# A change to a kernel

A Trainium2 kernel in raw Bass. Each change is traced through the code before it is run; then its result is given, and at the end why.

## The inputs

From the reference program:

~~~python
kernel_name = 'mk_adaln_d1_jaxref_r8_02c83b'
~~~

The reference program's inputs, by name, type and shape:

~~~text
L0_attn_x: float32 [2, 512, 512]
L0_attn_wq: float32 [512, 4096]
L0_attn_wk: float32 [512, 1024]
L0_attn_wv: float32 [512, 1024]
L0_attn_wo: float32 [4096, 512]
L0_ffn_w12: float32 [1024, 512]
L0_ffn_b12: float32 [1024]
L0_ffn_w3: float32 [512, 512]
L0_ffn_b3: float32 [512]
L0_c: float32 [2, 512]
L0_wmod: float32 [512, 3072]
~~~

## The kernel

This version passes the check below. Parts that the changes do not touch are left out, as marked.

~~~python
import concourse.bass as bass
from concourse import mybir
from contextlib import ExitStack
import numpy as np
B, T, HID = 2, 512, 512
H, KV, HD = 32, 8, 128
FF = 512
P = 128
TT = T // P
KC = HID // P
REP = H // KV
STEPS = B * REP
# ... lines 13 to 18 left out
ROWS = sum(ROW_W)
# ... lines 20 to 22 left out
def adaln_block(nc, x, wq, wk, wv, wo, w12, b12, w3, b3, c, wmod, cos_t, sin_t, mask_t, ident_t, out):
    f32, f32r, i32 = mybir.dt.float32, mybir.dt.float32r, mybir.dt.int32
    ALU, ACT = mybir.AluOpType, mybir.ActivationFunctionType
    x_tiles = x.rearrange("b (i p) f -> p (b i) f", p=P)
# ... lines 27 to 32 left out
    w12_v = w12.rearrange("(m p) k -> p m k", p=P)
    w3_v = w3.rearrange("(n p) m -> p n m", p=P)
    st = ExitStack()
    with st:
        def sb(name, shape, dt=f32):
            return st.enter_context(nc.sbuf_tensor(name, shape, dt))
        def sem(name):
            return st.enter_context(nc.semaphore(name))
        cos_sb = sb("cos_sb", [P, T])
        sin_sb = sb("sin_sb", [P, T])
        mask_sb = sb("mask_sb", [P, T])
        ident = sb("ident", [P, P])
        acc = sb("acc", [P, B * TT, HID])
        wq_raw = sb("wq_raw", [P, KC, REP * HD])
        wk_raw = sb("wk_raw", [P, KC, HD])
        wv_raw = sb("wv_raw", [P, KC, HD])
        wo_raw = sb("wo_raw", [P, REP, HID])
# ... lines 50 to 62 left out
        probs = sb("probs", [P, 2, ROWS])
        q_tmp = sb("q_tmp", [P, 2, 2, T])
        k_tmp = sb("k_tmp", [P, 2, T])
        vT = sb("vT", [P, T])
# ... lines 67 to 69 left out
        mod = sb("mod", [P, 6 * KC, B])
        one_plus = sb("one_plus", [P, 2 * KC, B])
        gate_sign = sb("gate_sign", [P, 2 * KC, B])
        gate = sb("gate", [P, 2 * KC, B])
        b12T = sb("b12T", [P, 2 * FF // P])
        neg_b1 = sb("neg_b1", [P, FF // P])
        stats = sb("stats", [P, B * TT, 6])
        moments = sb("moments", [P, B * TT, 2])
# ... lines 78 to 83 stand in the diff
        row_sum = sb("row_sum", [P, 2, TT])
        row_inv = sb("row_inv", [P, 2, TT])
        def bank(name):
            return st.enter_context(nc.psum_tensor(name, [P, 512], f32))
        s_row1, s_row20, s_row3 = bank("s_row1"), bank("s_row20"), bank("s_row3")
        t_col0, t_col13 = bank("t_col0"), bank("t_col13")
        q_bank, x_bank, o_bank = bank("q_bank"), bank("x_bank"), bank("o_bank")
# ... lines 91 to 95 left out
        tables_in, x_in, c_in, wmod_in, wmod_b_in, b_in = (
            sem("tables_in"), [sem(f"x_in{b}") for b in range(B)], sem("c_in"), sem("wmod_in"),
            sem("wmod_b_in"), sem("b_in"))
        wq_in, wk_in, wv_in, wo_in = sem("wq_in"), sem("wk_in"), sem("wv_in"), sem("wo_in")
        wq_hi, wq_lo, wk_hi, wk_lo = sem("wq_hi"), sem("wq_lo"), sem("wk_hi"), sem("wk_lo")
        wv_hi, wv_lo, wo_hi, wo_lo = sem("wv_hi"), sem("wv_lo"), sem("wo_hi"), sem("wo_lo")
# ... lines 102 to 108 stand in the diff
            sem("k_proj"), sem("k_copied"), sem("k_cos"), sem("k_sin"), sem("k_sum"), sem("k_hi"), sem("k_lo"))
        v_proj, v_copied, v_turned, v_hi, v_lo = (
            sem("v_proj"), sem("v_copied"), sem("v_turned"), sem("v_hi"), sem("v_lo"))
        q_proj, q_copied, q_cos, q_sin, q_sum, q_hi, q_lo = (
            sem("q_proj"), sem("q_copied"), sem("q_cos"), sem("q_sin"), sem("q_sum"), sem("q_hi"), sem("q_lo"))
        scores_ready, rows_maxed, negmax_ready, exp_done = (
            sem("scores_ready"), sem("rows_maxed"), sem("negmax_ready"), sem("exp_done"))
        inv_ready, probs_normed = sem("inv_ready"), sem("probs_normed")
        pT_turned, pT_hi, pT_lo = sem("pT_turned"), sem("pT_hi"), sem("pT_lo")
        attn_done, attn_hi, attn_lo = sem("attn_done"), sem("attn_hi"), sem("attn_lo")
        wo_made, wo_added = sem("wo_made"), sem("wo_added")
# ... lines 120 to 129 stand in the diff
        h2T = attn
        k_flat = [k[:, :, :] for k in kT]
        v_flat = [v[:, :, :, :].rearrange("p b i d -> p b (i d)") for v in v_s]
        def x4_at(part, b, mc):
            if b == 1:
# ... lines 135 to 145 stand in the diff
                if per * g + off > 0:
                    eng.wait_ge(s, per * g + off)
            elif per + off > 0:
                eng.wait_ge(s, g * per + off)
            else:
# ... lines 151 to 160 stand in the diff
                return [w12T[s][:, u % KC, at:at + FF] for s in range(2)]
            return [w3T[s][:, u - 2 * KC, :] for s in range(2)]
        block = st.enter_context(nc.Block())
        @block.sync
        def _(sp):
            for b in range(B):
                sp.dma_start(acc[:, TT * b:TT * (b + 1), :], x_tiles[:, TT * b:TT * (b + 1), :]).then_inc(x_in[b], 16)
                if b == 0:
                    sp.dma_start(wmod_a[:, :, :], wmod_v[:, :, 0:2 * HID]).then_inc(wmod_in, 16)
            sp.dma_start(wk_raw[:, :, :], wk_v[:, :, 0:HD]).then_inc(wk_in, 16)
            sp.dma_start(wq_raw[:, :, :], wq_v[:, :, 0:REP * HD]).then_inc(wq_in, 16)
            sp.dma_start(wv_raw[:, :, :], wv_v[:, :, 0:HD]).then_inc(wv_in, 16)
# ... lines 173 to 175 left out
            sp.dma_start(wmod_a[:, :, :], wmod_v[:, :, 4 * HID:6 * HID]).then_inc(wmod_in, 16)
            sp.dma_start(wo_raw[:, :, :], wo_v[:, 0:REP, :]).then_inc(wo_in, 16)
            def next_weights(g):
                need(sp, wk_lo, 1, g, 1)
                sp.dma_start(wk_raw[:, :, :], wk_v[:, :, bass.ds((g + 1) * HD, HD)]).then_inc(wk_in, 16)
                need(sp, wq_lo, REP, g, REP)
                sp.dma_start(wq_raw[:, :, :], wq_v[:, :, bass.ds((g + 1) * (REP * HD), REP * HD)]).then_inc(wq_in, 16)
                need(sp, wv_lo, 1, g, 1)
                sp.dma_start(wv_raw[:, :, :], wv_v[:, :, bass.ds((g + 1) * HD, HD)]).then_inc(wv_in, 16)
                need(sp, wo_lo, REP, g, REP)
                sp.dma_start(wo_raw[:, :, :], wo_v[:, bass.ds((g + 1) * REP, REP), :]).then_inc(wo_in, 16)
            next_weights(0)
            with sp.Fori(1, KV - 1) as g:
# ... lines 189 to 205 stand in the diff
                sp.wait_ge(y_made, w + 1)
                sp.dma_start(out_tiles[:, w, :], acc[:, w, :]).then_inc(y_stored, 16)
            sp.wait_ge(y_stored, 16 * B * TT)
        @block.tensor
        def _(pe):
            def product(dst, lhs, rhs, chunks):
                todo = [(cc, a, b) for cc in chunks for a, b in PARTS]
                for k, (cc, a, b) in enumerate(todo):
                    last = pe.matmul(dst, lhs(a, cc), rhs(b, cc), start=(k == 0), stop=(k == len(todo) - 1))
                return last
# ... lines 216 to 264 left out
            def attend(g, j):
# ... lines 266 to 269 left out
                for k, cols in enumerate(((0,), (1, 3), (2,))):
                    need(pe, pT_lo, 3 * STEPS, g, 3 * j + k + 1)
                    for jj in cols:
                        for a, bb in PARTS:
                            last = pe.matmul(o_bank[:, jj * P:T], v_s[a][:, b, jj, :],
                                             pT[bb][:, COL_AT[jj]:COL_AT[jj] + COL_W[jj]],
                                             start=(jj == 0 and (a, bb) == PARTS[0]),
                                             stop=(jj == 2 and (a, bb) == PARTS[-1]))
                last.then_inc(attn_done, 1)
            def project_out(g, b, i, dst, g_off=0):
                need(pe, attn_lo, STEPS, g, STEPS * g_off + REP * (b + 1))
# ... lines 281 to 286 stand in the diff
                for j in range(STEPS):
                    scores(g, j)
                    if not (first and j == 0):
# ... lines 290 to 295 stand in the diff
                        else:
                            need(pe, v_lo, 2, g, 1)
# ... lines 298 to 309 left out
                    if j == 3:
                        if first:
                            pe.wait_ge(mod_read, 2)
                        else:
                            free_x_after_wo(g, 0)
                        project_v(g, 1, 1)
# ... lines 316 to 326 stand in the diff
                        free_x_after_wo(g, TT)
                        project_v(g, 0, 2)
                    if not (first and j == 0):
                        attend(g, j - 1)
                    if j in (1, 2) and not first:
                        free_x_after_wo(g, -TT + 2 * (j - 1) + 1)
# ... lines 333 to 346 stand in the diff
            modulation(wmod_a, 0, KC, x_bank)
            modulation(wmod_a[:, :, HID:2 * HID], KC, KC, x_bank)
# ... lines 349 to 367 left out
            group(0, first=True)
            with pe.Fori(1, KV - 1) as g:
# ... lines 370 to 426 stand in the diff
            def link(ins):
                chain[0] += 1
                ins.then_inc(dve_chain, 1)
                dve.wait_ge(dve_chain, chain[0])
            def cosine_k(g, m_off):
                need(dve, k_copied, 2, g, m_off + 1)
                nc.vector.tensor_tensor(k_tmp[:, 0, :], k_tmp[:, 0, :], cos_sb[:, :], ALU.mult).then_inc(k_cos, 1)
            def cosine_q(g, j):
                need(dve, q_copied, STEPS, g, j + 1)
                part = q_tmp[:, j % 2, 0, :]
                nc.vector.tensor_tensor(part, part, cos_sb[:, :], ALU.mult).then_inc(q_cos, 1)
# ... lines 438 to 469 left out
            def v_low(g, b, m_off):
                need(dve, v_hi, 2, g, m_off + 1)
                nc.vector.tensor_tensor(v_flat[1][:, b, :], x_bank[:, :], v_flat[0][:, b, :].bitcast(f32),
                                        ALU.subtract).then_inc(v_lo, 1)
            def add_out(g, w, w_off, first=False, src=None):
                src = x_bank if src is None else src
                need(dve, wo_made, STEPS, g, w_off + 1)
                if first:
                    nc.vector.tensor_copy(acc[:, w, :], src[:, :]).then_inc(wo_added, 1)
                else:
                    nc.vector.tensor_tensor(acc[:, w, :], src[:, :], acc[:, w, :], ALU.add).then_inc(wo_added, 1)
            def group(g, first=False, last=False):
                for j in range(STEPS):
                    maxima(g, j)
# ... lines 484 to 489 stand in the diff
                        add_out(g, TT + 2 * (j - 1), -TT + 2 * (j - 1))
                    if j in (5, 6):
                        add_out(g, 2 * (j - 5), 2 * (j - 5), first=first)
# ... lines 493 to 496 left out
                    if first and j == 2:
                        dve.wait_ge(mod_made, 4)
                        nc.vector.tensor_copy(mod[:, 2 * KC:6 * KC, :].rearrange("p m b -> p (m b)"),
                                              x_bank[:, 4 * KC:12 * KC]).then_inc(mod_read, 1)
# ... lines 501 to 503 left out
                        for a, m in enumerate((2, 5)):
                            src = mod[:, m * KC:(m + 1) * KC, :]
# ... lines 506 to 514 left out
                    if j in (1, 2) and not first:
                        add_out(g, TT + 2 * (j - 1) + 1, -TT + 2 * (j - 1) + 1)
                    if j in (5, 6):
                        add_out(g, 2 * (j - 5) + 1, 2 * (j - 5) + 1, first=first)
                    if j == 3:
# ... lines 520 to 539 stand in the diff
            nc.vector.tensor_tensor(c_silu[:, :, :], c_silu[:, :, :], cT[:, :, :], ALU.mult).then_inc(c_ready, 1)
# ... lines 541 to 548 stand in the diff
            def modulate_x(b):
                for k in range(KC):
# ... lines 551 to 554 left out
                    nc.vector.tensor_scalar(k_tmp[:, u % 2, :], ln_banks[b][k][:, :], one_plus[:, k, b:b + 1],
                                            mod[:, k, b:b + 1], ALU.mult, ALU.add).then_inc(h_ready, 1)
# ... lines 557 to 559 left out
            nc.vector.tensor_copy(mod[:, 0:2 * KC, :].rearrange("p m b -> p (m b)"),
                                  x_bank[:, 0:4 * KC]).then_inc(mod_read, 1)
# ... lines 562 to 569 left out
            group(0, first=True)
            with dve.Fori(1, KV - 1) as g:
# ... lines 572 to 649 stand in the diff
            def split_hi(dst, src, done):
                nc.scalar.activation(dst, src, ACT.Copy).then_inc(done, 1)
            def wq_high(g, h, g_off):
                need(act, wq_in, 16, g, 16 * (g_off + 1))
                need(act, q_proj, STEPS, g, STEPS * g_off - REP + h + 1)
                split_hi(wq_s[0][:, h, :, :], wq_raw[:, :, h * HD:(h + 1) * HD], wq_hi)
# ... lines 656 to 682 left out
            half = HD // 2
# ... lines 684 to 707 left out
            def v_high(g, b, m_off):
                need(act, attn_done, STEPS, g, REP * (m_off - 1))
                need(act, v_turned, 2, g, m_off + 1)
                split_hi(v_flat[0][:, b, :], x_bank[:, :], v_hi)
            def attn_high(g, j):
                need(act, attn_done, STEPS, g, j + 1)
# ... lines 714 to 719 stand in the diff
                        probs_high(g, j - 1)
                    exponents(g, j)
                    if not (last and j + 2 >= STEPS):
                        q_copy(g, j + 2)
                    if j == 1:
# ... lines 725 to 730 stand in the diff
                        k_copy(g, 2)
                    if j == 3:
                        v_copy(g, 1)
                    if j == 7 and not last:
                        v_copy(g, 2)
                    if not (first and j == 0):
# ... lines 737 to 742 stand in the diff
                        v_high(g, 0, 2)
                    if j == 1 and not last:
# ... lines 745 to 754 stand in the diff
            for dst, src in ((ident, ident_t), (cos_sb, cos_t), (sin_sb, sin_t), (mask_sb, mask_t)):
                act.dma_start(dst[:, :], src).then_inc(tables_in, 16)
            act.dma_start(b12T[:, :], b12.rearrange("(m p) -> p m", p=P), allow_slow_non_contiguous=True).then_inc(b_in, 16)
            act.wait_ge(c_in, 32)
            nc.scalar.activation(c_exp[:, :, :], cT[:, :, :], ACT.Exp, scale=-1.0).then_inc(c_exped, 1)
# ... lines 760 to 780 left out
            group(0, first=True)
            with act.Fori(1, KV - 1) as g:
# ... lines 783 to 818 stand in the diff
                nc.gpsimd.tensor_tensor(dst, src, hi.bitcast(f32), ALU.subtract).then_inc(done, 1)
            def wq_low(g, h, g_off):
                need(pool, wq_hi, REP, g, REP * g_off + h + 1)
                split_lo(wq_s[1][:, h, :, :], wq_raw[:, :, h * HD:(h + 1) * HD], wq_s[0][:, h, :, :], wq_lo)
# ... lines 823 to 851 left out
            def group(g, first=False, last=False):
                for j in range(STEPS):
# ... lines 854 to 860 left out
                        k_turn(g, 1)
                    if j == 4 and not last:
# ... lines 863 to 877 stand in the diff
                    wq_low(0, 0, 0)
                b, k = u // KC, u % KC
# ... lines 880 to 890 left out
            q_low(0, 1)
            group(0, first=True)
# ... lines 893 to 907 stand in the diff
    wavelen = 2.0 * np.pi / inv
    smooth = (orig_max / wavelen - lo_ff) / (hi_ff - lo_ff)
# ... lines 910 to 938 left out
~~~

## The check

Each version is built for the chip and then run in the instruction-level simulator with its race detector on. The run must end, and the outputs must be finite and agree with the reference within bounds. A version can fail by a data race, a semaphore race, a deadlock, NaN or inf, wrong values, a read of memory that it has not written, or a refusal by the build. The simulator fills memory that was never written with NaN and refuses most reads of bytes that still belong to an earlier tile.

## Change 1, to the kernel above

~~~diff
--- before.py
+++ after.py
@@ -78,6 +78,7 @@
         rstd = sb("rstd", [P, B * TT, 1])
         var_eps = sb("var_eps", [P, B * TT, 1])
         newton = sb("newton", [P, B * TT, 1])
+        shift = sb("shift", [P, B * TT, 1])
         wait_mark = sb("wait_mark", [P, 2, 3])
         row_max = sb("row_max", [P, 2, TT])
         neg_max = sb("neg_max", [P, 2, TT])
@@ -102,7 +103,7 @@
         dve_chain = sem("dve_chain")
         c_exped, c_ready, mod_made, mod_read, mod_ready = (
             sem("c_exped"), sem("c_ready"), sem("mod_made"), sem("mod_read"), sem("mod_ready"))
-        moments_ready = sem("moments_ready")
+        stats_made, moments_ready, norm_ready = sem("stats_made"), sem("moments_ready"), sem("norm_ready")
         x_normed, x_turned, h_ready, h_hi, h_lo = (
             sem("x_normed"), sem("x_turned"), sem("h_ready"), sem("h_hi"), sem("h_lo"))
         k_proj, k_copied, k_cos, k_sin, k_sum, k_hi, k_lo = (
@@ -120,10 +121,12 @@
         w12_in, w3_in, f_turned, f_hi, f_lo = sem("w12_in"), sem("w3_in"), sem("f_turned"), sem("f_hi"), sem("f_lo")
         gate_wide, gate_turned, gate_copied = sem("gate_wide"), sem("gate_turned"), sem("gate_copied")
         xr_in = [sem(f"xr_in{i}") for i in range(2)]
-        x_used, x1_normed, h2_turned, h2_ready, h2_hi, h2_lo = (
-            sem("x_used"), sem("x1_normed"), sem("h2_turned"), sem("h2_ready"), sem("h2_hi"), sem("h2_lo"))
-        b3_in, up_made, e_made, u_made, x4_made, x4_hi, x4_lo = (
-            sem("b3_in"), sem("up_made"), sem("e_made"), sem("u_made"), sem("x4_made"), sem("x4_hi"), sem("x4_lo"))
+        x_gated, x1_made, x1_normed, h2_turned, h2_ready, h2_hi, h2_lo = (
+            sem("x_gated"), sem("x1_made"), sem("x1_normed"), sem("h2_turned"), sem("h2_ready"), sem("h2_hi"),
+            sem("h2_lo"))
+        b3_in, gate_b3, x1_b3, up_made, e_made, x4_made, x4_hi, x4_lo = (
+            sem("b3_in"), sem("gate_b3"), sem("x1_b3"), sem("up_made"), sem("e_made"), sem("x4_made"), sem("x4_hi"),
+            sem("x4_lo"))
         down_made, y_made, y_stored = sem("down_made"), sem("y_made"), sem("y_stored")
         w12T = hT
         w3T = [w[:, :, :, :].rearrange("p r k d -> p r (k d)") for w in wq_s]
@@ -135,11 +138,11 @@
                 return wo_s[part][:, mc, :]
             return (k_flat, v_flat)[mc // 2][part][:, mc % 2, :]
         xn2 = q_tmp[:, :, :, :].rearrange("p s c t -> p (s c) t")
-        h2_tmp = k_tmp
         x_ring = [wk_raw[:, :, :].rearrange("p k d -> p (k d)"), wv_raw[:, :, :].rearrange("p k d -> p (k d)")]
-        p_flat = probs[:, :, :].rearrange("p s n -> p (s n)")
-        gate_w = [[p_flat[:, (2 * a + b) * HID:(2 * a + b + 1) * HID] for b in range(B)] for a in range(2)]
-        b3_w = p_flat[:, 4 * HID:5 * HID]
+        h2_tmp = [probs[:, 0, i * T:(i + 1) * T] for i in range(2)]
+        gate_w = [[k_tmp[:, 0, :], k_tmp[:, 1, :]], [cos_sb[:, :], sin_sb[:, :]]]
+        b3_w = vT[:, :]
+        gate_b3_w = [mask_sb[:, :], vT[:, :]]
         PARTS = [(0, 0), (0, 1), (1, 0)]
         def need(eng, s, per, g, off):
             if isinstance(g, int):
@@ -151,10 +154,13 @@
                 assert per * (KV - 2) + off <= 0
         def head(j):
             return j // STEPS, j % STEPS // REP, j % REP
-        h2_banks = [t_col13, q_bank, x_bank, o_bank]
-        up_banks = [s_row1, s_row20, s_row3, t_col0]
-        up_raw = [wq_raw[:, :, :], wo_raw[:, :, :]]
-        up_tmp = [(up_raw[s][:, 0, :], up_raw[s][:, 1, :]) for s in range(2)]
+        ln2_banks = [[s_row20, s_row3, q_bank, x_bank], [t_col0, t_col13, s_row1, o_bank]]
+        up_banks = [(s_row20, s_row3), (q_bank, x_bank)]
+        out_banks = [t_col0, t_col13, s_row1, o_bank]
+        up_tmp = [(wo_raw[:, 2 * i, :], wo_raw[:, 2 * i + 1, :]) for i in range(2)]
+        y_tmp = [wq_raw[:, i, :] for i in range(TT)]
+        f_banks = [q_bank] * 3 + [x_bank, q_bank] * 4 + [x_bank]
+        f_before = [max([v for v in range(u) if f_banks[v] is f_banks[u]], default=None) for u in range(3 * KC)]
         def f_place(u):
             if u < 2 * KC:
                 at = (u // KC) * FF
@@ -189,17 +195,18 @@
                 next_weights(g)
             sp.wait_ge(wq_lo, REP * KV)
             sp.dma_start(wq_raw[:, :, :], w12_v[:, 0:4, :]).then_inc(w12_in, 16)
+            sp.wait_ge(wk_lo, KV)
+            sp.dma_start(x_ring[0], x_tiles[:, 0, :]).then_inc(xr_in[0], 16)
+            sp.wait_ge(wv_lo, KV)
+            sp.dma_start(x_ring[1], x_tiles[:, 1, :]).then_inc(xr_in[1], 16)
             sp.wait_ge(wo_lo, REP * KV)
             sp.dma_start(wo_raw[:, :, :], w12_v[:, 4:8, :]).then_inc(w12_in, 16)
-            for w in range(B * TT):
-                if w == 0:
-                    sp.wait_ge(wk_lo, KV)
-                if w == 1:
-                    sp.wait_ge(wv_lo, KV)
-                if w >= 2:
-                    sp.wait_ge(x_used, w - 1)
+            sp.wait_ge(v_turned, 2 * KV)
+            sp.dma_start(b3_w, b3.rearrange("(a n) -> a n", a=1).to_broadcast([P, HID])).then_inc(b3_in, 16)
+            for w in range(2, B * TT):
+                sp.wait_ge(x1_made, w - 1)
                 sp.dma_start(x_ring[w % 2], x_tiles[:, w, :]).then_inc(xr_in[w % 2], 16)
-                if w == 1:
+                if w == 3:
                     sp.wait_ge(f_turned, KC)
                     sp.dma_start(wq_raw[:, :, :], w3_v).then_inc(w3_in, 16)
             for w in range(B * TT):
@@ -281,6 +288,20 @@
                 need(pe, wo_lo, REP, g, REP * (g_off + 1))
                 product(dst, lambda a, h: attn[a][:, REP * b + h, i * P:(i + 1) * P],
                         lambda a, h: wo_s[a][:, h, :], range(REP)).then_inc(wo_made, 1)
+            def turn_gate(n, bank, src):
+                pe.wait_ge(gate_wide, n + 1)
+                for k in range(KC):
+                    last = pe.transpose(bank[:, k * P:(k + 1) * P], src[:, k * P:(k + 1) * P], ident[:, :])
+                last.then_inc(gate_turned, 1)
+            def turn_f(u):
+                if f_before[u] is not None:
+                    pe.wait_ge(f_lo, f_before[u] + 1)
+                src, rows = ((wq_raw, u), (wo_raw, u - KC), (wq_raw, u - 2 * KC))[u // KC]
+                if u % KC == 0:
+                    pe.wait_ge((w12_in, w12_in, w3_in)[u // KC], (16, 32, 16)[u // KC])
+                for i in range(4):
+                    last = pe.transpose(f_banks[u][:, i * P:(i + 1) * P], src[:, i, rows * P:(rows + 1) * P], ident[:, :])
+                last.then_inc(f_turned, 1)
             def free_x_after_wo(g, w_off):
                 need(pe, wo_added, STEPS, g, w_off)
             def group(g, first=False, last=False):
@@ -290,6 +311,13 @@
                         turn_probs(g, j - 1)
                     if not (last and j + 2 >= STEPS):
                         project_q(g, j + 2)
+                    if last and j == 6:
+                        need(pe, q_copied, STEPS, g, STEPS)
+                        turn_f(0)
+                    if last and j == 7:
+                        turn_f(2)
+                        free_x_after_wo(g, TT)
+                        turn_f(3)
                     if j == 0:
                         if first:
                             need(pe, v_lo, 2, g, 1)
@@ -316,11 +344,14 @@
                     if j == 4 and not last:
                         need(pe, v_lo, 2, g, 2)
                         project_k(g, 0, 2)
+                    if j == 4 and last:
+                        need(pe, v_lo, 2, g, 2)
+                        turn_gate(0, x_bank, gate_w[0][0])
                     if j in (5, 6):
                         if j == 5 and not last:
                             need(pe, k_copied, 2, g, 3)
                         if j == 5 and last:
-                            need(pe, v_lo, 2, g, 2)
+                            pe.wait_ge(gate_copied, 2)
                         free_x_after_wo(g, 2 * (j - 5))
                         project_out(g, 0, 2 * (j - 5), x_bank[:, :])
                     if j == 7 and not last:
@@ -333,14 +364,16 @@
                         project_out(g, 1, 2 * (j - 1) + 1, x_bank[:, :], g_off=-1)
                     if j == 3:
                         turn_v(g, 1)
+                    if j == 4 and last:
+                        pe.wait_ge(gate_copied, 1)
+                        turn_gate(1, x_bank, gate_w[0][1])
                     if j in (5, 6):
                         free_x_after_wo(g, 2 * (j - 5) + 1)
                         project_out(g, 0, 2 * (j - 5) + 1, x_bank[:, :])
                     if j == 7 and not last:
                         turn_v(g, 2)
-                    if j == 7 and last:
-                        free_x_after_wo(g, TT)
-                        need(pe, q_copied, STEPS, g, STEPS)
+                    if last and j >= 6:
+                        turn_f((1, 4)[j - 6])
             pe.wait_ge(tables_in, 64)
             pe.wait_ge(c_ready, 1)
             pe.wait_ge(wmod_in, 16)
@@ -370,57 +403,64 @@
                 group(g)
             group(KV - 1, last=True)
             turn_probs(KV - 1, STEPS - 1, final=True)
-            def turn_f(u, src):
-                if u >= 2:
-                    pe.wait_ge(f_lo, u - 1)
-                for i in range(4):
-                    last = pe.transpose((q_bank, x_bank)[u % 2][:, i * P:(i + 1) * P], src(i), ident[:, :])
-                last.then_inc(f_turned, 1)
-            pe.wait_ge(w12_in, 32)
-            for u in range(KC):
-                turn_f(u, lambda i: wq_raw[:, i, u * P:(u + 1) * P])
+            for b in range(B):
+                turn_gate(B + b, ln2_banks[0][b], gate_w[1][b])
+            for u in range(5, 2 * KC):
+                turn_f(u)
             attend(KV - 1, STEPS - 1)
-            for u in range(KC):
-                turn_f(KC + u, lambda i: wo_raw[:, i, u * P:(u + 1) * P])
-            pe.wait_ge(pT_lo, 3 * STEPS * KV)
-            out_banks = [s_row1, s_row20, s_row3, t_col0]
+            def turn_x1(b):
+                pe.wait_ge(x1_normed, TT * (b + 1))
+                for k in range(KC):
+                    for i in range(TT):
+                        last = pe.transpose(ln2_banks[b][k][:, i * P:(i + 1) * P], xn2[:, i, k * P:(k + 1) * P], ident[:, :])
+                    last.then_inc(h2_turned, 1)
+            turn_f(2 * KC)
+            turn_f(2 * KC + 1)
             for i in range(TT):
                 project_out(KV - 1, 1, i, out_banks[i][:, :])
-            pe.wait_ge(w3_in, 16)
-            for u in range(4):
-                turn_f(2 * KC + u, lambda i: wq_raw[:, i, u * P:(u + 1) * P])
-            for a in range(2):
-                for b in range(B):
-                    pe.wait_ge(gate_wide, B * a + b + 1)
-                    if B * a + b >= 1:
-                        pe.wait_ge(gate_copied, B * a + b)
-                    for k in range(KC):
-                        last = pe.transpose(o_bank[:, k * P:(k + 1) * P], xn2[:, k, 0:P], ident[:, :])
-                    last.then_inc(gate_turned, 1)
-            pe.wait_ge(f_lo, 3 * KC)
-            pe.wait_ge(gate_copied, 2 * B)
-            for b in range(B):
-                pe.wait_ge(x1_normed, TT * (b + 1))
-                if b == 1:
-                    pe.wait_ge(y_made, TT)
-                for k in range(KC):
+                if i == 0:
+                    turn_f(2 * KC + 2)
+                    turn_f(2 * KC + 3)
+                if i == 2:
+                    pe.wait_ge(f_lo, 3 * KC)
+                    pe.wait_ge(gate_copied, 2 * B)
+                    turn_x1(0)
+            def up(b, m):
+                u = TT * b + m
+                if u >= 2:
+                    pe.wait_ge(x4_made, u - 1)
+                for half in range(2):
+                    col = half * FF + m * P
+                    todo = [(k, a, bb) for k in range(KC) for a, bb in PARTS]
+                    for n, (k, a, bb) in enumerate(todo):
+                        if m == 0 and half == 0 and (a, bb) == PARTS[0]:
+                            pe.wait_ge(h2_lo, KC * b + k + 1)
+                        last = pe.matmul(up_banks[u % 2][half][:, :], w12T[a][:, k, col:col + P],
+                                         h2T[bb][:, REP * b + k, :], start=(n == 0), stop=(n == len(todo) - 1))
+                    last.then_inc(up_made, 1)
+            def down(b):
+                for ms in (range(FF // P - 1), [FF // P - 1]):
+                    pe.wait_ge(x4_lo, KC * b + ms[-1] + 1)
                     for i in range(TT):
-                        last = pe.transpose(h2_banks[k][:, i * P:(i + 1) * P], xn2[:, i, k * P:(k + 1) * P], ident[:, :])
-                    last.then_inc(h2_turned, 1)
-                pe.wait_ge(h2_lo, KC * (b + 1))
-                if b == 0:
+                        for m in ms:
+                            for a, bb in PARTS:
+                                last = pe.matmul(out_banks[i][:, :], x4_at(a, b, m)[:, i * P:(i + 1) * P], w3T[bb][:, m, :],
+                                                 start=(m == 0 and (a, bb) == PARTS[0]),
+                                                 stop=(m == FF // P - 1 and (a, bb) == PARTS[-1]))
+                        if len(ms) == 1:
+                            last.then_inc(down_made, 1)
+            for m in range(FF // P):
+                up(0, m)
+                if m == 2:
                     pe.wait_ge(wo_added, STEPS * KV)
-                for m in range(FF // P):
-                    if TT * b + m >= 2:
-                        pe.wait_ge(x4_made, TT * b + m - 1)
-                    for half in range(2):
-                        col = half * FF + m * P
-                        product(up_banks[2 * (m % 2) + half][:, :], lambda a, k: w12T[a][:, k, col:col + P],
-                                lambda a, k: h2T[a][:, REP * b + k, :], range(KC)).then_inc(up_made, 1)
-                pe.wait_ge(x4_lo, KC * (b + 1))
-                for i in range(TT):
-                    product(h2_banks[i][:, :], lambda a, m: x4_at(a, b, m)[:, i * P:(i + 1) * P],
-                            lambda a, m: w3T[a][:, m, :], range(FF // P)).then_inc(down_made, 1)
+                    turn_x1(1)
+            up(1, 0)
+            pe.wait_ge(h2_ready, B * KC)
+            down(0)
+            for m in range(1, FF // P):
+                up(1, m)
+            pe.wait_ge(y_made, TT)
+            down(1)
         @block.vector
         def _(dve):
             chain = [0]
@@ -484,6 +524,9 @@
                     if not (first and j == 0):
                         probs_low(g, j - 1)
                     normalise(g, j)
+                    if last and j >= 6:
+                        for u in ((0,), (2, 3))[j - 6]:
+                            f_low(u)
                     if not (last and j + 2 >= STEPS):
                         cosine_q(g, j + 2)
                     if j in (1, 2) and not first:
@@ -520,20 +563,47 @@
                         v_low(g, 1, 1)
                     if j == 7 and not last:
                         v_low(g, 0, 2)
-            def layer_norm_stats(w, src):
-                link(nc.vector.bn_stats(stats[:, w, :], src))
-                nc.vector.bn_aggr(moments[:, w, :], stats[:, w, :]).then_inc(moments_ready, 1)
+                    if last and j == 3:
+                        dve.wait_ge(k_lo, 2 * KV)
+                        for b in range(B):
+                            spread_gate(0, b)
+                    if last and j == 6:
+                        f_low(1)
+                        dve.wait_ge(q_sum, STEPS * KV)
+                        for b in range(B):
+                            spread_gate(1, b)
+                        for w in range(2):
+                            x1_stats(w)
+                    if last and j == 7:
+                        f_low(4)
+            def moments_of(b, done):
+                dve.wait_ge(stats_made, TT * done)
+                for w in range(TT * b, TT * (b + 1)):
+                    last = nc.vector.bn_aggr(moments[:, w, :], stats[:, w, :])
+                last.then_inc(moments_ready, 1)
+                dve.wait_ge(moments_ready, done)
             def norm_scale(b, done):
-                dve.wait_ge(moments_ready, done)
+                moments_of(b, done)
                 w = slice(TT * b, TT * (b + 1))
                 v, y, t = var_eps[:, w, :], rstd[:, w, :], newton[:, w, :]
                 link(nc.vector.tensor_scalar(v, moments[:, w, 1:2], EPS, None, ALU.add))
                 link(nc.vector.tensor_scalar(y.bitcast(i32), v.bitcast(i32), -0.5, float(0x5f3759df), ALU.mult, ALU.add))
                 for _ in range(3):
                     link(nc.vector.tensor_tensor(t, y, y, ALU.mult))
-                    link(nc.vector.tensor_tensor(t, t, v, ALU.mult))
-                    link(nc.vector.tensor_scalar(t, t, -0.5, 1.5, ALU.mult, ALU.add))
-                    link(nc.vector.tensor_tensor(y, y, t, ALU.mult))
+                    link(nc.vector.scalar_tensor_tensor(out=t, in0=t, scalar=-0.5, in1=v, op0=ALU.mult, op1=ALU.mult))
+                    link(nc.vector.scalar_tensor_tensor(out=y, in0=t, scalar=1.5, in1=y, op0=ALU.add, op1=ALU.mult))
+                nc.vector.scalar_tensor_tensor(out=shift[:, w, :], in0=moments[:, w, 0:1], scalar=-1.0, in1=y,
+                                               op0=ALU.mult, op1=ALU.mult).then_inc(norm_ready, 1)
+            def f_low(u):
+                dve.wait_ge(f_hi, u + 1)
+                dst = f_place(u)
+                nc.vector.tensor_tensor(dst[1], f_banks[u][:, :], dst[0].bitcast(f32), ALU.subtract).then_inc(f_lo, 1)
+            def spread_gate(a, b):
+                nc.vector.tensor_copy(gate_w[a][b].rearrange("p (k t) -> p k t", k=KC),
+                                      gate[:, a * KC:(a + 1) * KC, b:b + 1].to_broadcast([P, KC, P])).then_inc(gate_wide, 1)
+            def x1_stats(w):
+                dve.wait_ge(x1_made, w + 1)
+                nc.vector.bn_stats(stats[:, w, :], acc[:, w, :]).then_inc(stats_made, 1)
             dve.wait_ge(c_exped, 1)
             link(nc.vector.tensor_scalar(c_exp[:, :, :], c_exp[:, :, :], 1.0, None, ALU.add))
             link(nc.vector.reciprocal(c_silu[:, :, :], c_exp[:, :, :]))
@@ -541,8 +611,8 @@
             def norm_x(b):
                 dve.wait_ge(x_in[b], 16)
                 for w in range(TT * b, TT * (b + 1)):
-                    layer_norm_stats(w, acc[:, w, :])
-                norm_scale(b, TT * (b + 1))
+                    nc.vector.bn_stats(stats[:, w, :], acc[:, w, :]).then_inc(stats_made, 1)
+                norm_scale(b, b + 1)
                 for w in range(TT * b, TT * (b + 1)):
                     nc.vector.tensor_scalar(acc[:, w, :], acc[:, w, :], moments[:, w, 0:1], rstd[:, w, :],
                                             ALU.subtract, ALU.mult).then_inc(x_normed, 1)
@@ -572,78 +642,50 @@
                 group(g)
             group(KV - 1, last=True)
             probs_low(KV - 1, STEPS - 1)
-            def f_low(u):
-                dve.wait_ge(f_hi, u + 1)
-                dst, bnk = f_place(u), (q_bank, x_bank)[u % 2]
-                nc.vector.tensor_tensor(dst[1], bnk[:, :], dst[0].bitcast(f32), ALU.subtract).then_inc(f_lo, 1)
-            for u in range(KC):
+            for u in range(5, 2 * KC):
                 f_low(u)
             attn_low(KV - 1, STEPS - 1)
-            for u in range(KC, 2 * KC):
-                f_low(u)
-            for i, src in enumerate([s_row1, s_row20, s_row3, t_col0]):
-                add_out(KV - 1, TT + i, TT + i, src=src)
-            for u in range(2 * KC, 3 * KC):
-                f_low(u)
-            for a in range(2):
-                for b in range(B):
-                    if B * a + b >= 1:
-                        dve.wait_ge(gate_turned, B * a + b)
-                    for k in range(KC):
-                        last = nc.vector.tensor_scalar(xn2[:, k, 0:P], ident[:, :], 0.0, gate[:, a * KC + k, b:b + 1],
-                                                       ALU.mult, ALU.add)
-                    last.then_inc(gate_wide, 1)
-            dve.wait_ge(gate_copied, 2 * B)
-            dve.wait_ge(b3_in, 16)
-            def second_norm(b):
-                for w in range(TT * b, TT * (b + 1)):
-                    link(nc.vector.tensor_tensor(acc[:, w, :], acc[:, w, :], gate_w[0][b], ALU.mult))
-                    dve.wait_ge(xr_in[w % 2], 16 * (w // 2 + 1))
-                    nc.vector.tensor_tensor(acc[:, w, :], acc[:, w, :], x_ring[w % 2], ALU.add).then_inc(x_used, 1)
-                    dve.wait_ge(x_used, w + 1)
-                    layer_norm_stats(w, acc[:, w, :])
-                norm_scale(b, TT * (B + b + 1))
-                for w in range(TT * b, TT * (b + 1)):
-                    if b == 1:
-                        dve.wait_ge(h2_turned, KC)
-                    nc.vector.tensor_scalar(xn2[:, w % TT, :], acc[:, w, :], moments[:, w, 0:1], rstd[:, w, :],
-                                            ALU.subtract, ALU.mult).then_inc(x1_normed, 1)
-            def modulate_x1(b):
-                for k in range(KC):
-                    u = KC * b + k
-                    dve.wait_ge(h2_turned, u + 1)
-                    if u >= 2:
-                        dve.wait_ge(h2_lo, u - 1)
-                    nc.vector.tensor_scalar(h2_tmp[:, u % 2, :], h2_banks[k][:, :], one_plus[:, KC + k, b:b + 1],
-                                            mod[:, 3 * KC + k, b:b + 1], ALU.mult, ALU.add).then_inc(h2_ready, 1)
-            def gate_up(b):
-                for m in range(FF // P):
-                    u = TT * b + m
-                    e, r = up_tmp[u % 2]
-                    x1b, x2b = up_banks[2 * (m % 2)], up_banks[2 * (m % 2) + 1]
-                    dve.wait_ge(e_made, u + 1)
-                    link(nc.vector.tensor_scalar(e, e, 1.0, None, ALU.add))
-                    link(nc.vector.reciprocal(r, e))
-                    link(nc.vector.scalar_tensor_tensor(out=e, in0=x1b[:, :], scalar=b12T[:, m:m + 1], in1=r,
-                                                        op0=ALU.add, op1=ALU.mult))
-                    dve.wait_ge(up_made, 2 * (u + 1))
-                    nc.vector.scalar_tensor_tensor(out=r, in0=x2b[:, :], scalar=b12T[:, KC + m:KC + m + 1], in1=e,
-                                                   op0=ALU.add, op1=ALU.mult).then_inc(x4_made, 1)
+            x1_stats(2)
+            x1_stats(3)
+            f_low(2 * KC)
+            f_low(2 * KC + 1)
+            norm_scale(0, B + 1)
+            for i in range(TT):
+                add_out(KV - 1, TT + i, TT + i, src=out_banks[i])
+                if i == 0:
+                    f_low(2 * KC + 2)
+                    f_low(2 * KC + 3)
+                if i >= 1:
+                    x1_stats(TT + i - 1)
+            def gate_up(u):
+                m = u % TT
+                e, r = up_tmp[u % 2]
+                x1b, x2b = up_banks[u % 2]
+                dve.wait_ge(e_made, u + 1)
+                link(nc.vector.tensor_scalar(e, e, 1.0, None, ALU.add))
+                link(nc.vector.reciprocal(r, e))
+                link(nc.vector.scalar_tensor_tensor(out=e, in0=x1b[:, :], scalar=b12T[:, m:m + 1], in1=r,
+                                                    op0=ALU.add, op1=ALU.mult))
+                dve.wait_ge(up_made, 2 * (u + 1))
+                nc.vector.scalar_tensor_tensor(out=r, in0=x2b[:, :], scalar=b12T[:, KC + m:KC + m + 1], in1=e,
+                                               op0=ALU.add, op1=ALU.mult).then_inc(x4_made, 1)
             def finish(b):
+                if b == 1:
+                    dve.wait_ge(y_made, TT)
                 for i in range(TT):
                     w = TT * b + i
-                    tmp = up_tmp[i % 2][0]
                     dve.wait_ge(down_made, w + 1)
-                    link(nc.vector.tensor_tensor(tmp, h2_banks[i][:, :], b3_w, ALU.add))
-                    link(nc.vector.tensor_tensor(tmp, tmp, gate_w[1][b], ALU.mult))
-                    nc.vector.tensor_tensor(acc[:, w, :], acc[:, w, :], tmp, ALU.add).then_inc(y_made, 1)
-            second_norm(0)
-            modulate_x1(0)
-            second_norm(1)
+                    link(nc.vector.tensor_tensor(y_tmp[i], out_banks[i][:, :], gate_w[1][b], ALU.mult))
+                    dve.wait_ge(x1_b3, w + 1)
+                    nc.vector.tensor_tensor(acc[:, w, :], acc[:, w, :], y_tmp[i], ALU.add).then_inc(y_made, 1)
             gate_up(0)
+            x1_stats(2 * TT - 1)
+            norm_scale(1, B + 2)
+            for u in range(1, TT + 1):
+                gate_up(u)
             finish(0)
-            modulate_x1(1)
-            gate_up(1)
+            for u in range(TT + 1, 2 * TT):
+                gate_up(u)
             finish(1)
         @block.scalar
         def _(act):
@@ -714,6 +756,12 @@
                 if j >= 0:
                     need(act, wo_made, STEPS, g, TT * (j // REP - 1))
                 split_hi(attn[0][:, j % STEPS, :], o_bank[:, :], attn_hi)
+            def f_high(u):
+                act.wait_ge(f_turned, u + 1)
+                split_hi(f_place(u)[0], f_banks[u][:, :], f_hi)
+            def gate_copy(n, bank):
+                act.wait_ge(gate_turned, n + 1)
+                split_hi(gate_w[n // B][n % B], bank[:, :], gate_copied)
             def group(g, first=False, last=False):
                 for j in range(STEPS):
                     if not (first and j == 0):
@@ -725,6 +773,11 @@
                         k_high(g, 1, 1)
                     if j == 5 and not last:
                         k_high(g, 0, 2)
+                    if last and j == 4:
+                        gate_copy(0, x_bank)
+                    if last and j >= 6:
+                        for u in ((0,), (2, 3))[j - 6]:
+                            f_high(u)
                     if j == 0:
                         k_copy(g, 1)
                     if j == 4 and not last:
@@ -737,6 +790,10 @@
                         attn_high(g, j - 1)
                     if not (last and j + 2 >= STEPS):
                         q_high(g, j + 2)
+                    if last and j == 4:
+                        gate_copy(1, x_bank)
+                    if last and j >= 6:
+                        f_high((1, 4)[j - 6])
                     if j == 3:
                         v_high(g, 1, 1)
                     if j == 7 and not last:
@@ -745,10 +802,10 @@
                         wk_high(g, 1)
                     if j == 5 and not last:
                         wv_high(g, 1)
-                    if 3 <= j <= 6 and not last:
-                        wq_high(g, j - 3, 1)
-                    if j in (3, 4):
-                        for r in range(2 * (j - 3), 2 * (j - 3) + 2):
+                    if j >= 4 and not last:
+                        wq_high(g, j - 4, 1)
+                    if j == 3:
+                        for r in range(REP):
                             wo_high(g, r, first)
             act.dma_start(cT[:, :, 0], c[0, :].rearrange("(k p) -> p k", p=P), allow_slow_non_contiguous=True).then_inc(c_in, 16)
             act.dma_start(cT[:, :, 1], c[1, :].rearrange("(k p) -> p k", p=P), allow_slow_non_contiguous=True).then_inc(c_in, 16)
@@ -783,36 +840,49 @@
                 group(g)
             group(KV - 1, last=True)
             probs_high(KV - 1, STEPS - 1)
-            def f_high(u):
-                act.wait_ge(f_turned, u + 1)
-                split_hi(f_place(u)[0], (q_bank, x_bank)[u % 2][:, :], f_hi)
-            for u in range(KC):
+            for b in range(B):
+                gate_copy(B + b, ln2_banks[0][b])
+            for u in range(5, 2 * KC):
                 f_high(u)
             attn_high(KV - 1, STEPS - 1)
-            for u in range(KC, 3 * KC):
+            for u in range(2 * KC, 3 * KC):
                 f_high(u)
-            act.wait_ge(pT_turned, 3 * STEPS * KV)
-            act.dma_start(b3_w, b3.rearrange("(a n) -> a n", a=1).to_broadcast([P, HID])).then_inc(b3_in, 16)
-            for a in range(2):
-                for b in range(B):
-                    act.wait_ge(gate_turned, B * a + b + 1)
-                    split_hi(gate_w[a][b], o_bank[:, :], gate_copied)
-            for b in range(B):
+            def norm_x1(b):
+                act.wait_ge(norm_ready, B + b + 1)
+                if b == 1:
+                    act.wait_ge(h2_turned, KC)
+                for w in range(TT * b, TT * (b + 1)):
+                    nc.scalar.activation(xn2[:, w % TT, :], acc[:, w, :], ACT.Identity, bias=shift[:, w, :],
+                                         scale=rstd[:, w, :]).then_inc(x1_normed, 1)
+            def modulate_x1(b):
                 for k in range(KC):
                     u = KC * b + k
+                    act.wait_ge(h2_turned, u + 1)
+                    if u >= 2:
+                        act.wait_ge(h2_lo, u - 1)
+                    nc.scalar.activation(h2_tmp[u % 2], ln2_banks[b][k][:, :], ACT.Identity,
+                                         bias=mod[:, 3 * KC + k, b:b + 1],
+                                         scale=one_plus[:, KC + k, b:b + 1]).then_inc(h2_ready, 1)
                     act.wait_ge(h2_ready, u + 1)
-                    split_hi(h2T[0][:, REP * b + k, :], h2_tmp[:, u % 2, :], h2_hi)
-                for m in range(FF // P):
-                    u = TT * b + m
-                    act.wait_ge(up_made, 2 * u + 1)
-                    if u >= 2:
-                        act.wait_ge(x4_lo, u - 1)
-                    if b == 1 and m < 2:
-                        act.wait_ge(y_made, TT)
-                    nc.scalar.activation(up_tmp[u % 2][0], up_banks[2 * (m % 2)][:, :], ACT.Exp,
-                                         bias=neg_b1[:, m:m + 1], scale=-1.0).then_inc(e_made, 1)
-                    act.wait_ge(x4_made, u + 1)
-                    split_hi(x4_at(0, b, m), up_tmp[u % 2][1], x4_hi)
+                    split_hi(h2T[0][:, REP * b + k, :], h2_tmp[u % 2], h2_hi)
+            def up_exp(u):
+                act.wait_ge(up_made, 2 * u + 1)
+                if u >= 2:
+                    act.wait_ge(x4_lo, u - 1)
+                nc.scalar.activation(up_tmp[u % 2][0], up_banks[u % 2][0][:, :], ACT.Exp,
+                                     bias=neg_b1[:, u % TT:u % TT + 1], scale=-1.0).then_inc(e_made, 1)
+            norm_x1(0)
+            modulate_x1(0)
+            up_exp(0)
+            for u in range(B * TT):
+                if u + 1 < B * TT:
+                    up_exp(u + 1)
+                act.wait_ge(x4_made, u + 1)
+                split_hi(x4_at(0, u // TT, u % TT), up_tmp[u % 2][1], x4_hi)
+                if u == 0:
+                    norm_x1(1)
+                if u == 1:
+                    modulate_x1(1)
         @block.gpsimd
         def _(pool):
             def split_lo(dst, src, hi, done):
@@ -863,15 +933,25 @@
                         k_turn(g, 2)
                     if not (last and j + 2 >= STEPS):
                         q_low(g, j + 2)
+                    if last and j >= 6:
+                        first_residual(2 * (j - 6))
+                        first_residual(2 * (j - 6) + 1)
                     if j == 1 and not last:
                         wk_low(g, 1)
                     if j == 5 and not last:
                         wv_low(g, 1)
-                    if 3 <= j <= 6 and not last:
-                        wq_low(g, j - 3, 1)
-                    if j in (3, 4):
-                        for r in range(2 * (j - 3), 2 * (j - 3) + 2):
+                    if j >= 4 and not last:
+                        wq_low(g, j - 4, 1)
+                    if j == 3:
+                        for r in range(REP):
                             wo_low(g, r)
+            def first_residual(w):
+                pool.wait_ge(wo_added, STEPS * (KV - 1) + w + 1)
+                pool.wait_ge(gate_copied, w // TT + 1)
+                nc.gpsimd.tensor_tensor(acc[:, w, :], acc[:, w, :], gate_w[0][w // TT], ALU.mult).then_inc(x_gated, 1)
+                pool.wait_ge(x_gated, w + 1)
+                pool.wait_ge(xr_in[w % 2], 16 * (w // 2 + 1))
+                nc.gpsimd.tensor_tensor(acc[:, w, :], acc[:, w, :], x_ring[w % 2], ALU.add).then_inc(x1_made, 1)
             wk_low(0, 0)
             for u in range(B * KC):
                 if u == KC:
@@ -893,15 +973,46 @@
             with pool.Fori(1, KV - 1) as g:
                 group(g)
             group(KV - 1, last=True)
-            for b in range(B):
-                for k in range(KC):
-                    u = KC * b + k
-                    pool.wait_ge(h2_hi, u + 1)
-                    split_lo(h2T[1][:, REP * b + k, :], h2_tmp[:, u % 2, :], h2T[0][:, REP * b + k, :], h2_lo)
-                for m in range(FF // P):
-                    u = TT * b + m
-                    pool.wait_ge(x4_hi, u + 1)
-                    split_lo(x4_at(1, b, m), up_tmp[u % 2][1], x4_at(0, b, m), x4_lo)
+            def h2_low(u):
+                pool.wait_ge(h2_hi, u + 1)
+                place = REP * (u // KC) + u % KC
+                split_lo(h2T[1][:, place, :], h2_tmp[u % 2], h2T[0][:, place, :], h2_lo)
+            def x4_low(u):
+                pool.wait_ge(x4_hi, u + 1)
+                split_lo(x4_at(1, u // TT, u % TT), up_tmp[u % 2][1], x4_at(0, u // TT, u % TT), x4_lo)
+            def gate_bias(b):
+                if b == 0:
+                    pool.wait_ge(rows_maxed, 3 * STEPS * KV)
+                    pool.wait_ge(gate_copied, 2 * B)
+                    pool.wait_ge(b3_in, 16)
+                else:
+                    pool.wait_ge(gate_b3, 1)
+                nc.gpsimd.tensor_tensor(gate_b3_w[b], b3_w, gate_w[1][b], ALU.mult).then_inc(gate_b3, 1)
+            def add_bias(w):
+                pool.wait_ge(x1_normed, w + 1)
+                pool.wait_ge(gate_b3, w // TT + 1)
+                nc.gpsimd.tensor_tensor(acc[:, w, :], acc[:, w, :], gate_b3_w[w // TT], ALU.add).then_inc(x1_b3, 1)
+            for w in range(TT, 2 * TT - 1):
+                first_residual(w)
+            for k in range(KC):
+                h2_low(k)
+            first_residual(2 * TT - 1)
+            gate_bias(0)
+            x4_low(0)
+            add_bias(0)
+            add_bias(1)
+            x4_low(1)
+            add_bias(2)
+            add_bias(3)
+            for k in range(KC):
+                h2_low(KC + k)
+            x4_low(2)
+            gate_bias(1)
+            x4_low(3)
+            for i in range(TT):
+                add_bias(TT + i)
+            for u in range(TT, 2 * TT):
+                x4_low(u)
 def rope_tables():
     theta, factor, hi_ff, lo_ff, orig_max = 500000.0, 8.0, 4.0, 1.0, 1024
     inv = 1.0 / theta ** (np.arange(0, HD, 2, dtype=np.float64) / HD)
~~~

### Trace

1. The diff in order.
- Allocations: `shift` is added, 32 bytes per partition. New semaphores are `stats_made`, `norm_ready`, `x_gated`, `x1_made`, `gate_b3`, `x1_b3`.
- Aliases: `h2_tmp` is in `probs` slot 0, `gate_w` in `k_tmp`, `cos_sb`, `sin_sb`, `b3_w` in `vT`, `gate_b3_w` in `mask_sb` and `vT`. `y_tmp` is in `wq_raw`, `up_tmp` in `wo_raw`.
- Banks: new `ln2_banks`, `up_banks`, `out_banks`, `f_banks`, `f_before`.
- SP: the x ring loads, the second w12 load, b3 and w3 are reordered.
- PE: `turn_gate` and `turn_f(0..4)` enter the last group; `turn_x1`, `up` and `down` are rewritten.
- DVE: `f_low`, `spread_gate`, `x1_stats`, a fused Newton step, a new `finish`.
- ACT: `f_high`, `gate_copy`, `norm_x1`, `modulate_x1`, `up_exp`; `wq_high` moves to j=4..7 and all `wo_high` to j=3.
- Pool: matching low parts, `first_residual`, `gate_bias`, `add_bias`.

2. Weight schedule. Could `wq_low` at j=4..7 starve `project_q`? PE at j=6 projects step 8, head 0, whose low part is made at j=4. Head 1 is made at j=5 and used at j=7; heads 2 and 3 are made at j=6 and 7 and used at j=0 and 1 of the next group. `next_weights(1)` waits `wq_lo` 8, reached at group 0 j=7, before group 1 needs it at j=4. This closes. `wo_high` at j=3 follows the j=1,2 `project_out` calls that last read the previous `wo_s`.

3. Gates. `spread_gate(0, b)` writes `k_tmp` behind `dve.wait_ge(k_lo, 2 * KV)`. `turn_gate(0)` waits `gate_wide` 1 and `v_lo`, so `x_bank` is free. `turn_gate(1)` waits `gate_copied` 1, and j=5 waits `gate_copied` 2. `cos_sb` and `sin_sb` are overwritten after `q_sum` STEPS*KV = 64. `turn_gate(2)` and `turn_gate(3)` use `s_row20` and `s_row3` after the last `turn_probs`; the targets of `final=True` are in left-out lines.

4. LayerNorm. `stats_made` reaches 4, 8, 12, 16 against TT*done for done = 1..4. Newton gives t=y², t=(-0.5t)v, y=(t+1.5)y, which is right. `shift` = -mean*rstd, and Identity with `scale=rstd` and `bias=shift` yields (x-mean)*rstd. `norm_ready` waits 3 and 4, matching its third and fourth increments.

5. The residual. Group 7 has `wo_added` 56 after j=2, so w=0 is ready at 57, which is `STEPS * (KV - 1) + w + 1`. The ring: SP loads w=2 after `x1_made` 1, so pool has already passed the wait on `xr_in[0]` 16 and used the slot. Load 4 follows `x1_made` 3. No two increments of one `xr_in` overlap. This closes.

6. The f pipeline. `f_banks` has 3+8+1 = 12 entries. `turn_f`, `f_high` and `f_low` all run in order u=0..11. For u=1 the predecessor is 0, for u=5 it is 3, for u=11 it is 9, each guarded by `f_lo`. `f_high(0)` writes `hT[0]` after `f_turned` 1, later in the PE queue than every `project_q`. The w3 load into `wq_raw` waits `f_turned` 4, when u=0..3 have been read.

7. Does the PE wait on `w12_in` name one DMA? Two DMAs increment it. First, `sp.dma_start(wq_raw[:, :, :], w12_v[:, 0:4, :]).then_inc(w12_in, 16)` after `wq_lo` 32, reached in group 6 j=7. Second, `sp.dma_start(wo_raw[:, :, :], w12_v[:, 4:8, :]).then_inc(w12_in, 16)` after `wk_lo` 8, `wv_lo` 8 and `wo_lo` 32. The last of these is reached in group 7 j=3. SP never waits for the first DMA's completion in between.

PE now does `pe.wait_ge((w12_in, w12_in, w3_in)[u // KC], (16, 32, 16)[u // KC])`: for u=0, at group 7 j=6, it waits for 16. By then the second DMA can already be in flight, since its gate opened near j=3 and no condition depends on PE passing this wait. A value of 16 can be, for example, 10 completions of the first and 6 of the second.

The removed code had only `pe.wait_ge(w12_in, 32)`, which needs both in full.

8. Does queue order rescue step 7? Both DMAs are on the SP queue. The Trainium skill's DMA page says completion is not FIFO per issuing engine, and that two DMAs in flight sharing one semaphore let a wait for the first pass before it has landed. Could another wait prove the first DMA complete before the second is issued? The intervening waits are on `wk_lo`, `wv_lo` and `wo_lo`, all pool increments over attention weights. None reads the new `wq_raw`. Its only readers are `turn_f(0..3)`, behind the suspect wait. The suspicion stands: an ambiguous semaphore wait, and behind it a possible early read of `wq_raw`.

9. The tail, for deadlock. Pool does residuals 4..6, `h2_low(0..3)`, residual 7. PE does `project_out` 0..2, `turn_x1(0)`, `project_out` 3, `up(0,0)`. DVE reaches `gate_up(0)` after `x1_stats(6)`, then `x1_stats(7)` needs residual 7, which needs `h2_lo` work fed by `turn_x1(0)`. This progresses. ACT at u=1 does `up_exp(2)` (needs `x4_lo` 1, pool `x4_low(0)`), the split, then `modulate_x1(1)`. Its u=6 wait on `h2_lo` 5 is met by pool after `x4_low(1)`, whose `x4_hi` 2 came earlier. `up_exp(4)` needs `up_made` 9 from `up(1, 0)`, whose `x4_made` 3 is available. `finish(0)` precedes `gate_up(5)`, while `down(0)` needs only `x4_lo` 4. No cycle is found.

10. Tail banks. `up(0, 0)` overwrites `s_row20` after `h2_lo` 1, hence after that bank was modulated, and `s_row3` after `h2_lo` 4. `turn_x1(1)` waits `wo_added` 64 for `out_banks`. `down(0)` waits `h2_ready` 8, and `down(1)` waits `y_made` 4. Each `down` bank has one `start`, at m=0, so accumulation survives the split.

11. Bias. `vT` is loaded after `v_turned` 16; `gate_bias(0)` writes `mask_sb` after `rows_maxed` 192, whose count per step is in left-out lines. `gate_bias(1)` waits `gate_b3` 1 before its in-place write. `add_bias` waits `x1_normed`, and `finish` waits `x1_b3`. The values come to x1 + gate*(down + b3).

12. Weighing. The many aliases and the reordered tail hold where printed. The one fault found is the `w12_in` wait for 16 while two unordered 16-increment DMAs may both be running. It depends on no data and is structural, so a detector of semaphore races should meet it at `turn_f(0)`. The forecast is a semaphore race, with a data race on `wq_raw` as the same fault's other face.

Verdict before the run: it fails with a semaphore race (chance of passing: 23 in 100).

### Result

The version failed with a semaphore race.

~~~text
SemaphoreRace: PE (I-2197) waits for semaphore $166 w12_in >= 16, which can be met by SP (I-107) (incremented it to 16) and also by SP (I-113) (incremented it to 32): on hardware the wait may pass after either.
~~~

## Trying a fix

Steps 7 and 8 found this fault: PE I-2197 is `turn_f(0)` waiting for `w12_in` 16, SP I-107 the load into `wq_raw`, and I-113 the load into `wo_raw`. As long as both loads share `w12_in` and PE waits for 16, I-113 must be ordered after I-107's completion; an SP wait supplies that without another semaphore.

~~~diff
--- before.py
+++ after.py
@@ -201,4 +201,5 @@
             sp.dma_start(x_ring[1], x_tiles[:, 1, :]).then_inc(xr_in[1], 16)
             sp.wait_ge(wo_lo, REP * KV)
+            sp.wait_ge(w12_in, 16)
             sp.dma_start(wo_raw[:, :, :], w12_v[:, 4:8, :]).then_inc(w12_in, 16)
             sp.wait_ge(v_turned, 2 * KV)
~~~

The second load is now issued only after all 16 increments of the first, so its increments are ordered after those that PE's wait for 16 counts, and 32 still means both. SP waits only on its own earlier DMA, so no cycle arises. The printed `xr_in` loads are already separated by `x1_made`. A fault hidden in the reordered tail or in the left-out bank uses remains the main risk; a pass is likelier than not. Chance of passing: 77 in 100.

The patched version passed the check.

The run confirms that the added SP wait removes the race and builds no deadlock in the simulator; the patched version was not run on a chip. The patch cures the fault but adds more order than needed. It gives up the overlap of the two w12 loads and holds back the SP loads issued after them, `b3_w` included. A semaphore for each load would keep that overlap.

## Why change 1 failed

The Trainium skill's DMA page gives the rule: two DMAs in flight on one semaphore can fill a partial count together, and completion is not FIFO per issuing engine. The earlier kernel shared the semaphore too, but waited only for the full total, so both loads had to be complete. By that page a chip could be harmed too, as PE could transpose part of `wq_raw` before it has landed; whether the timing ever lines up there was not run.

The trace in hindsight. The forecast was right. Step 7 decided it, and step 8 showed that no intervening SP wait orders the two loads. Step 9 is incomplete where it says "`down(0)` needs only `x4_lo` 4". PE also passes `pe.wait_ge(h2_ready, B * KC)`, which is 8, just before `down(0)`; step 10 states this. The conclusion stands, since pool runs all of `h2_low(4..7)` before `x4_low(2)`, so `x4_lo` 4 already implies `h2_ready` 8. Steps 3 and 11 rested partly on left-out lines, the `final=True` targets and the `rows_maxed` count per step. The failing result does not settle those doubts, but the patched version keeps these lines and passes.

To carry over. When a change splits one wait for the total of several DMAs into partial waits, check that each partial count can be reached only by the DMAs it is meant for; if increments of a later DMA can help to fill it, give each its own semaphore, or issue the later one only after a wait for the earlier one's full count.
